# A change to a kernel

A Trainium2 kernel in raw Bass. Each change is traced through the code before it is run; then its result is given, and at the end why.

## The inputs

From the reference program:

~~~python
kernel_name = 'mk_conv_seq_d1_conv_nchw256_r2_398f8d'
_drawn_inputs = setup_inputs
def setup_inputs(seed: int=0):
    np.random.seed(seed)
    _w = jnp.asarray
    def _rec_inputs():
        import jax
        import jax.numpy as jnp
        _gk = jax.random.key(seed)
        x = -0.0002928 + 1 * jax.random.normal(jax.random.fold_in(_gk, 1), (4, 128, 32, 32), jnp.float32)
        return x
    x = _rec_inputs()
    def _L0_conv_setup():
        import jax, jax.numpy as jnp
        import numpy as np
        EPS = 1e-05
        N_GROUPS = 4
        key = jax.random.key(seed)
        ks = jax.random.split(key, 4)
        B, C, H, W = (4, 128, 32, 32)
        x = jax.random.normal(ks[0], (B, C, H, W), dtype=jnp.float32)
        gn_gamma = jnp.ones((C,), dtype=jnp.float32)
        gn_beta = jnp.zeros((C,), dtype=jnp.float32)
        w_qkv = jax.random.normal(ks[1], (3 * C, C), dtype=jnp.float32) / np.sqrt(C)
        b_qkv = jnp.zeros((3 * C,), dtype=jnp.float32)
        w_out = jax.random.normal(ks[2], (C, C), dtype=jnp.float32) / np.sqrt(C)
        b_out = jnp.zeros((C,), dtype=jnp.float32)
        return {'x': x, 'gn_gamma': gn_gamma, 'gn_beta': gn_beta, 'w_qkv': w_qkv, 'b_qkv': b_qkv, 'w_out': w_out, 'b_out': b_out}
    _L0_conv_all = _L0_conv_setup()
    _L0_conv_in = {k: v for k, v in _L0_conv_all.items() if k in ('gn_gamma', 'gn_beta', 'w_qkv', 'b_qkv', 'w_out', 'b_out')}
    del _L0_conv_all
    return {'x': x, 'L0_conv_gn_gamma': _L0_conv_in['gn_gamma'], 'L0_conv_gn_beta': _L0_conv_in['gn_beta'], 'L0_conv_w_qkv': _L0_conv_in['w_qkv'], 'L0_conv_b_qkv': _L0_conv_in['b_qkv'], 'L0_conv_w_out': _L0_conv_in['w_out'], 'L0_conv_b_out': _L0_conv_in['b_out']}
def setup_inputs(seed=0):
    import zlib
    import numpy as np
    out = dict(_drawn_inputs(seed))
    spreads = {'L0_conv_gn_gamma': (1.0, 0.2),
     'L0_conv_gn_beta': (0.0, 0.1),
     'L0_conv_b_qkv': (0.0, 0.1),
     'L0_conv_b_out': (0.0, 0.1)}
    factors = {}
    for name, (base, spread) in spreads.items():
        noise = np.random.default_rng([zlib.crc32(name.encode()), seed]).standard_normal(out[name].shape)
        drawn = base * np.exp(spread * noise) if base else spread * noise
        out[name] = jnp.asarray(drawn.astype(out[name].dtype))
    for name, factor in factors.items():
        out[name] = (out[name] * factor).astype(out[name].dtype)
    return out
~~~

## The kernel

This version passes the check below. Parts that the changes do not touch are left out, as marked.

~~~python
import concourse.bass as bass
from concourse import mybir
from contextlib import ExitStack
def attention_kernel(nc, x, vectors, weights, out):
    fp32 = mybir.dt.float32
    fp32r = mybir.dt.float32r
    ALU = mybir.AluOpType
    ACT = mybir.ActivationFunctionType
    AX = mybir.AxisListType
    BATCHES, C, H, W = x.shape
    N = H * W
    GROUPS = 4
    CG = C // GROUPS
    EPS = 1e-5
    SCALE = float(C) ** -0.5
    HALF = 512
    HALVES = N // HALF
    QUARTER = HALF // 2
    BLOCKS = N // 128
    QB = HALF // 128
    KT = N // 128
    RING = 4
    FIRST = 128
    SPLIT = 640
    JOBS = 5
    Z0, V0, V1, Z1, V2 = range(JOBS)
    JOB_SLOT = {4: Z0, 5: V0, 6: V1, 7: Z1}
    JOB_BANK = {Z0: 0, V0: 1, V1: 0, Z1: 1}
    V_TILES = {V0: (0, 3), V1: (3, 6), V2: (6, 8)}
    V_NO = {V0: 0, V1: 1, V2: 2}
    VW = C + 2
    SQ = 4
    GROUP = QB * N
    GROUPS_OF_FOUR = BATCHES * HALVES
    SWAPPED = range(1, 7)
    LAST = GROUPS_OF_FOUR - 1
    PARTED = {1: "vector", 2: "vector", 3: "gpsimd"}
    HOME = (0, 1, 4, 0, 1, 4, 0)
    HOME_BEFORE = {3: 0, 4: 1, 5: 2, 6: 3}
    DIAGONAL_SLOTS = {"scalar": {7: 0, 8: 1}, "gpsimd": {6: 2, 8: 3}}
    MID_PARTED = ((4, 2, "gpsimd"), (4, 3, "gpsimd"), (5, 1, "vector"), (5, 2, "gpsimd"), (5, 3, "vector"))
    MIX = {n: [(0, 1)] for n in range(4, 10)}
# ... lines 43 to 49 left out
    with ctx:
        def sb(name, shape, dt=fp32):
            return ctx.enter_context(nc.sbuf_tensor(name, shape, dt))
        def ps(name, shape):
            return ctx.enter_context(nc.psum_tensor(name, shape, fp32))
        def sem(name):
            return ctx.enter_context(nc.semaphore(name))
        xs = sb("xs", [C, BATCHES, N])
        vecs = sb("vecs", [C, 6])
        GAMMA, BETA, BQ, BK, BV, BOUT = (vecs[:, i:i + 1] for i in range(6))
        ws = sb("ws", [128, 4, C])
        WQ_T, WK_T, WV, WOUT_T = (ws[:, i, :] for i in range(4))
# ... lines 62 to 70 left out
        wv_out = sb("wv_out", [C, VW])
# ... lines 72 to 96 left out
        with nc.sbuf_tensor("crossed", [128, 5, GROUP], fp32) as crossed:
# ... lines 98 to 104 left out
        scores = ps("scores", [128, 2, N])
        turned = ps("turned", [128, 2, HALF])
        mixed = ps("mixed", [128, 2, HALF])
        DEV, VARIANCE = 400, 416
        setup = scores[:, 1, :]
        last_banks = [scores[:, 0, 0:QUARTER], mixed[:, 1, 0:QUARTER]]
        SET_W, SET_V, SET_OUT, SET_U, SET_S, SET_G, SET_Z = 0, 256, 384, 385, 386, 512, 640
        centred, first_z = z_full[:, 0:FIRST], z_full[:, FIRST:2 * FIRST]
        s_x = [[sem(f"x_loaded_{b}_{h}") for h in range(HALVES if b < 2 else 1)] for b in range(BATCHES)]
        s_w = sem("weights_loaded")
        s_vecs = sem("vectors_loaded")
        s_blank = sem("blank_made")
        s_const = sem("constants_made")
# ... lines 118 to 123 left out
        s_negated = sem("negated_mean_kept")
        s_rstd = sem("rstd_ready")
        s_norm = sem("norm_ready")
        s_bias_product = sem("bias_product_ready")
        s_w_turned = sem("weights_turned")
        s_wqk = sem("turned_weights_copied")
        s_folded = sem("folds_done")
        s_fold = sem("fold_and_its_head_ready")
        s_fold_lo = sem("fold_tail_ready")
        s_setup = sem("setup_vectors_ready")
        s_centred = sem("first_input_centred")
        s_scale = sem("first_scale_ready")
        s_y0 = sem("first_y_pieces_ready")
# ... lines 137 to 144 left out
        s_v0 = sem("first_v_projected")
        s_v = sem("v_ready")
# ... lines 147 to 155 left out
        s_key_bias = sem("key_bias_ready")
# ... lines 157 to 179 left out
        def after(b, i, k):
            return (b, i + k) if i + k < BLOCKS else (b + 1, i + k - BLOCKS)
        def job_count(b, job):
            return JOBS * (b - 1) + job + 1
        def swapped(n):
            return n // QB in SWAPPED
        def turns(n):
            return n if n < QB else n - QB * len(SWAPPED)
        def swaps(group):
            return sum(16 * (SQ * SQ - (SQ if g == 1 else 0)) for g in SWAPPED if g <= group and g % 2 == group % 2)
        def diagonal_square(of, g):
            return crossed[32 * g:32 * g + 32, of, g * N:(g + 1) * N]
        def copy_of_turned(home, n, j):
            return home[:, 4 * j:4 * j + 4, n % QB * 128:(n % QB + 1) * 128]
        def whole_home(group):
            return crossed[:, HOME[group], :].rearrange("p (v q) -> p v q", v=KT)
        def pair_of_tiles(flat, k):
            return flat.rearrange("p (g v q) -> p g v q", g=SQ, v=KT)[:, :, 2 * k:2 * k + 2, :].rearrange("p g v q -> p g (v q)")
        def tile_by_query(flat, k):
            return flat.rearrange("p (g v u c) -> p v u g c", g=SQ, v=KT, u=QB)[:, k, :, :, :]
        def flat(tile):
            return tile.rearrange("p v q -> p (v q)")
        MID_HEADS = [y_hi[:, 0, :], y_lo[:, 0, :], z_hi[:, 0, :], z_lo[:, 0, :], y_hi[:, 0, :]]
        MID_TAILS = {4: pt_hi, 5: tails_5}
        MID_NUMBER = {(group, k): n for n, (group, k, _) in enumerate(MID_PARTED)}
        def mid_tails_made(group, k):
            n = MID_NUMBER[group, k]
            return len([p for p in MID_PARTED[:n + 1] if p[2] == MID_PARTED[n][2]])
        def squares_by_query(head):
            return head.rearrange("p (g q) -> p g q", g=SQ)
        def mid_tail(engine, group, k):
            n = MID_NUMBER[group, k]
            engine.wait_ge(s_mid_heads, n + 1)
            engine.tensor_tensor(pair_of_tiles(flat(MID_TAILS[group]), k), pair_of_tiles(crossed[:, HOME[group], :], k),
                                 squares_by_query(MID_HEADS[n]).bitcast(fp32),
                                 ALU.subtract).then_inc(s_mid_tails[MID_PARTED[n][2]], 1)
        def tails_of_pair(engine, k):
            engine.wait_ge(s_heads, k)
            engine.tensor_tensor(pair_of_tiles(flat(tails_6), k), pair_of_tiles(crossed[:, HOME[6], :], k),
                                 pair_of_tiles(flat(heads_6), k).bitcast(fp32), ALU.subtract).then_inc(s_tails[PARTED[k]], 1)
        def turned_tiles(j):
            return turned[:, j, :].rearrange("p (v q) -> p v q", v=4)
        @block_ctx.sync
        def _(sp):
            def load_halves(b):
                for h in range(HALVES):
                    half = slice(h * HALF, (h + 1) * HALF)
                    sp.dma_start(xs[:, b, half], x_v[b, :, half]).then_inc(s_x[b][h], 16)
# ... lines 228 to 233 left out
            def swap(group):
                sp.wait_ge(s_flipped, QB * group)
                if group in HOME_BEFORE:
                    sp.wait_ge(s_mixed, KT * (HOME_BEFORE[group] + 1))
                for k in range(1 if group == 1 else 0, SQ):
                    for g in (0, 2, 1, 3):
                        t = g ^ k
                        sp.dma_start(crossed[32 * t:32 * t + 32, HOME[group], g * N:(g + 1) * N],
                                     crossed[32 * g:32 * g + 32, 2 + group % 2, t * N:(t + 1) * N]
                                     ).then_inc(s_swapped[group % 2], 16)
            def store(group):
                b, g = group // HALVES, group % HALVES
                sp.wait_ge(s_result, group + 1)
                sp.dma_start(out_v[b, :, g * HALF:(g + 1) * HALF], result[:, g, :]).then_inc(s_stored[g], 16)
# ... lines 248 to 262 left out
        def _(pool):
# ... lines 264 to 275 left out
            def rstd_of(lo, hi, n):
                pool.wait_ge(s_var_eps, n)
                pool.tensor_tensor(rstd[:, lo:hi], var_eps[:, lo:hi], minus_half[:, lo:hi],
                                   ALU.pow).then_inc(s_rstd, 1)
            def y_tail(b, h):
                half = slice(h * HALF, (h + 1) * HALF)
                pool.wait_ge(s_y, b)
                pool.wait_ge(s_y_hi, b)
                pool.tensor_tensor(y_lo[:, b % 2, half], y[:, b % 2, half], y_hi[:, b % 2, half].bitcast(fp32),
                                   ALU.subtract).then_inc(s_y_lo, 1)
            def z_tail(b, h):
                half = slice(h * HALF, (h + 1) * HALF)
                pool.wait_ge(s_z_full, HALVES * (b - 1) + h + 1)
                pool.tensor_tensor(z_lo[:, b % 2, half], z_full[:, :], z_hi[:, b % 2, half].bitcast(fp32),
                                   ALU.subtract).then_inc(s_z_lo, 1)
            def normalised_input(b):
                pool.wait_ge(s_norm, b + 1)
                if b >= 2:
                    pool.wait_ge(s_pj, job_count(b - 1, Z0))
                pool.tensor_scalar(y[:, b % 2, :], xs[:, b, :], norm_a[:, b:b + 1], norm_b[:, b:b + 1],
                                   ALU.mult, ALU.add).then_inc(s_y, 1)
            def residual(group):
                b, g = group // HALVES, group % HALVES
                pool.wait_ge(s_biased, group + 1)
                pool.tensor_tensor(result[:, g, :], result[:, g, :], xs[:, b, g * HALF:(g + 1) * HALF],
                                   ALU.add).then_inc(s_result, 1)
            def normalise(b, i):
                pool.wait_ge(s_inv, BLOCKS * b + i + 1)
                pool.tensor_scalar(probs[:, i % RING, :], probs[:, i % RING, :], inv_sum[:, i:i + 1], 1.0,
                                   ALU.mult, ALU.mult).then_inc(s_probs, 1)
# ... lines 306 to 322 left out
            for b in range(BATCHES):
                for i in range(BLOCKS):
# ... lines 325 to 349 left out
                    if BLOCKS * b + i in DIAGONAL_SLOTS["gpsimd"]:
                        g = DIAGONAL_SLOTS["gpsimd"][BLOCKS * b + i]
                        pool.wait_ge(s_flipped, QB)
                        pool.wait_ge(s_probs, BLOCKS * b + i + 3)
                        pool.wait_ge(s_rstd, 3 if i == 0 else 2)
                        pool.wait_ge(s_z_lo, 2 if i == 0 else 1)
                        pool.tensor_copy(diagonal_square(HOME[1], g), diagonal_square(3, g)).then_inc(s_diagonal["gpsimd"], 1)
                        pool.wait_ge(s_diagonal["gpsimd"], len([n for n in DIAGONAL_SLOTS["gpsimd"] if n <= BLOCKS * b + i]))
# ... lines 358 to 361 left out
        def _(act):
            def y_head(b):
                act.wait_ge(s_y, b)
                act.activation(y_hi[:, b % 2, :], y[:, b % 2, :], ACT.Copy).then_inc(s_y_hi, 1)
            def value_copy(b, job, bank):
                lo, hi = V_TILES[job]
                if b >= 2:
                    act.wait_ge(s_mixed, KT * (HALVES * (b - 1) - 1) + hi)
                tiles = bank[:, 0:(hi - lo) * VW].rearrange("p (t c) -> p t c", c=VW)[:, :, 0:C]
                if b == BATCHES - 1:
                    act.activation(v_hi[:, lo:hi, :], tiles, ACT.Copy).then_inc(s_v_hi, 1)
                if b == BATCHES - 2:
                    act.activation(mid_v_hi[:, lo:hi, :], tiles, ACT.Copy).then_inc(s_mid_v_hi, 1)
                act.activation(v[:, b % 2, lo:hi, :], tiles, ACT.Copy).then_inc(s_v, 1)
            def projection_copy(b, job, bank):
                act.wait_ge(s_pj, job_count(b, job))
                if job in V_TILES:
                    value_copy(b, job, bank)
                    return
                half = slice(0, HALF) if job == Z0 else slice(HALF, N)
                act.activation(z_hi[:, b % 2, half], bank, ACT.Identity, bias=z_bias[:, :]).then_inc(s_z_hi, 1)
                h = 0 if job == Z0 else 1
                if h or b >= 2:
                    act.wait_ge(s_z_lo, HALVES * (b - 1) + h)
                act.activation(z_full[:, :], bank, ACT.Identity, bias=z_bias[:, :]).then_inc(s_z_full, 1)
            def exponentials(b, i):
                act.wait_ge(s_max, BLOCKS * b + i + 1)
                freed = BLOCKS * b + i - RING
                if freed >= 0 and swapped(freed):
                    act.wait_ge(s_flipped, freed - QB + 1)
                elif freed >= 0:
                    act.wait_ge(s_turned, 2 * (turns(freed) + 1))
                act.activation(probs[:, i % RING, :], scores[:, i % 2, :], ACT.Exp,
                               bias=neg_max[:, i:i + 1], scale=-1.0, accum_out=row_sum[:, i:i + 1]).then_inc(s_exp, 1)
            def turned_copy(n):
                group = n // QB
                if group == LAST:
                    act.wait_ge(s_mixed, KT * 5)
                act.wait_ge(s_turned, 2 * turns(n) + 1)
                if group != LAST:
                    act.activation(copy_of_turned(whole_home(group), n, 0), turned_tiles(0), ACT.Copy).then_inc(s_copied[0], 1)
                    return
                for j in range(2):
                    act.wait_ge(s_turned, 2 * turns(n) + j + 1)
                    act.activation(copy_of_turned(pt_hi, n, j), turned_tiles(j), ACT.Copy).then_inc(s_turned_hi, 1)
            def biased_result(group):
                b, g = group // HALVES, group % HALVES
                act.wait_ge(s_mixed, KT * (group + 1))
                if b >= 1:
                    act.wait_ge(s_stored[g], 16 * b)
                act.activation(result[:, g, :], mixed[:, g, :], ACT.Identity,
                               bias=out_bias[:, :]).then_inc(s_biased, 1)
            def mid_head(group, k):
                n = MID_NUMBER[group, k]
                act.wait_ge(s_swapped[group % 2], swaps(group))
                if n == 4:
                    act.wait_ge(s_mixed, KT * 5)
                act.activation(squares_by_query(MID_HEADS[n]), pair_of_tiles(crossed[:, HOME[group], :], k),
                               ACT.Copy).then_inc(s_mid_heads, 1)
            act.wait_ge(s_w_turned, 1)
            act.activation(wqk[:, :, :], setup[:, SET_W:SET_W + 2 * C].rearrange("p (t c) -> p t c", c=C),
                           ACT.Copy).then_inc(s_wqk, 1)
            act.wait_ge(s_folded, 1)
            act.activation(fold_hi[:, :], setup[:, SET_G:SET_G + C], ACT.Copy, scale=-SCALE).then_inc(s_fold, 1)
            act.activation(fold[:, :], setup[:, SET_G:SET_G + C], ACT.Copy, scale=-SCALE).then_inc(s_fold, 1)
            act.activation(z_bias[:, :], setup[:, SET_Z:SET_Z + 1], ACT.Copy, scale=-SCALE).then_inc(s_setup, 1)
            act.wait_ge(s_centred, 1)
            act.wait_ge(s_scale, 1)
            act.activation(y_hi[:, 0, 0:FIRST], centred, ACT.Identity, scale=norm_a[:, 0:1],
                           bias=BETA).then_inc(s_y0_hi, 1)
            act.wait_ge(s_z0, 1)
            act.wait_ge(s_setup, 1)
            act.activation(first_z, mixed[:, 1, 0:FIRST], ACT.Identity, bias=z_bias[:, :]).then_inc(s_z0_full, 1)
            act.wait_ge(s_norm, 1)
            act.activation(y_hi[:, 0, FIRST:SPLIT], xs[:, 0, FIRST:SPLIT], ACT.Identity, scale=norm_a[:, 0:1],
                           bias=norm_b[:, 0:1]).then_inc(s_y0_hi, 1)
            act.wait_ge(s_folded, 2)
            act.activation(wv_out[:, 0:C], setup[:, SET_V:SET_V + C], ACT.Copy).then_inc(s_setup, 1)
            act.activation(wv_out[:, C:C + 1], setup[:, SET_U:SET_U + 1], ACT.Copy, scale=SCALE).then_inc(s_setup, 1)
            act.activation(y_hi[:, 0, SPLIT:N], xs[:, 0, SPLIT:N], ACT.Identity, scale=norm_a[:, 0:1],
                           bias=norm_b[:, 0:1]).then_inc(s_y0_hi, 1)
            act.activation(bias_score[:, :], setup[:, SET_S:SET_S + 1], ACT.Copy, scale=SCALE).then_inc(s_setup, 1)
            act.activation(out_bias[:, :], setup[:, SET_OUT:SET_OUT + 1], ACT.Identity, bias=BOUT).then_inc(s_setup, 1)
            act.wait_ge(s_z0, 2)
            act.activation(z_hi[:, 0, FIRST:HALF], turned[:, 0, FIRST:HALF], ACT.Identity,
                           bias=z_bias[:, :]).then_inc(s_z0_hi, 1)
            def first_values(job, bank):
                act.wait_ge(s_v0, V_NO[job] + 1)
                value_copy(0, job, bank)
            first_values(V0, turned[:, 1, :])
            exponentials(0, 0)
            act.wait_ge(s_z0, 3)
            act.activation(z_hi[:, 0, HALF:N], mixed[:, 1, :], ACT.Identity,
                           bias=z_bias[:, :]).then_inc(s_z0_hi, 1)
            exponentials(0, 1)
            for b in range(BATCHES):
                last = b + 1 == BATCHES
                for i in range(BLOCKS):
# ... lines 460 to 482 left out
                    if BLOCKS * b + i in DIAGONAL_SLOTS["scalar"]:
                        g = DIAGONAL_SLOTS["scalar"][BLOCKS * b + i]
                        act.wait_ge(s_flipped, QB)
                        act.activation(diagonal_square(HOME[1], g), diagonal_square(3, g),
                                       ACT.Copy).then_inc(s_diagonal["scalar"], 1)
            act.wait_ge(s_swapped[0], swaps(6))
            for k in PARTED:
                act.activation(pair_of_tiles(flat(heads_6), k), pair_of_tiles(crossed[:, HOME[6], :], k),
                               ACT.Copy).then_inc(s_heads, 1)
        @block_ctx.vector
        def _(dve):
            steps_done = [0]
            def step(ins):
                steps_done[0] += 1
                ins.then_inc(s_step, 1)
            def half_stats(b, h):
                dve.wait_ge(s_x[b][h if b < 2 else 0], 16)
                step(dve.bn_stats(stats[:, b * HALVES + h, :], xs[:, b, h * HALF:(h + 1) * HALF]))
            def channel_stats(lo, hi):
                dve.wait_ge(s_step, steps_done[0])
                for b in range(lo, hi):
                    dve.bn_aggr(mean_var[:, b, :], stats[:, b * HALVES:(b + 1) * HALVES, :]
                                .rearrange("p a k -> p (a k)")).then_inc(s_means, 1)
            def channel_spreads(lo, hi, sums):
                dve.wait_ge(s_gmean, hi)
                dve.wait_ge(s_means, hi)
                for b in range(lo, hi):
                    deviation = sums[:, DEV + b:DEV + b + 1]
                    dve.scalar_tensor_tensor(out=spread[:, b:b + 1], in0=deviation, scalar=deviation,
                                             in1=mean_var[:, b, 1:2], op0=ALU.mult, op1=ALU.add).then_inc(s_spread, 1)
            def negated_means(lo, hi, sums):
                for b in range(lo, hi):
                    dve.tensor_tensor(negated_mean[:, b:b + 1], sums[:, DEV + b:DEV + b + 1], mean_var[:, b, 0:1],
                                      ALU.subtract).then_inc(s_negated, 1)
            def variances(lo, hi, n, sums):
                dve.wait_ge(s_gvar, n)
                dve.tensor_scalar(var_eps[:, lo:hi], sums[:, VARIANCE + lo:VARIANCE + hi], EPS, None,
                                  ALU.add).then_inc(s_var_eps, 1)
            def coefficients(lo, hi, n):
                dve.wait_ge(s_rstd, n)
                dve.wait_ge(s_negated, hi)
                step(dve.tensor_scalar(norm_a[:, lo:hi], rstd[:, lo:hi], GAMMA, None, ALU.mult))
                dve.wait_ge(s_step, steps_done[0])
                for b in range(lo, hi):
                    dve.tensor_scalar(norm_b[:, b:b + 1], negated_mean[:, b:b + 1], norm_a[:, b:b + 1], BETA,
                                      ALU.mult, ALU.add).then_inc(s_norm, 1)
            def value_tiles(job, bank):
                lo, hi = V_TILES[job]
                return bank[:, 0:(hi - lo) * VW].rearrange("p (t c) -> p t c", c=VW)
            def key_biases(b, job, bank):
                lo, hi = V_TILES[job]
                dve.tensor_scalar(key_bias[:, b % 2, lo:hi], value_tiles(job, bank)[:, :, C], bias_score[:, :], None,
                                  ALU.add).then_inc(s_key_bias, 1)
            def projection_vectors(b, job, bank):
                dve.wait_ge(s_v, 3 * b + V_NO[job] + 1)
                if b == BATCHES - 1:
                    lo, hi = V_TILES[job]
                    dve.wait_ge(s_v_hi, V_NO[job] + 1)
                    dve.tensor_tensor(v_lo[:, lo:hi, :], value_tiles(job, bank)[:, :, 0:C],
                                      v_hi[:, lo:hi, :].bitcast(fp32), ALU.subtract).then_inc(s_v_lo, 1)
                if b == BATCHES - 2:
                    lo, hi = V_TILES[job]
                    dve.wait_ge(s_mid_v_hi, V_NO[job] + 1)
                    dve.tensor_tensor(mid_v_lo[:, lo:hi, :], value_tiles(job, bank)[:, :, 0:C],
                                      mid_v_hi[:, lo:hi, :].bitcast(fp32), ALU.subtract).then_inc(s_mid_v_lo, 1)
# ... lines 548 to 551 left out
                if job == V2 and b + 1 < BATCHES:
                    variances(b + 1, b + 2, b + 2, bank)
            def first_z_tail(n, bank, lo, hi):
                dve.wait_ge(s_z0_hi, n)
                dve.scalar_tensor_tensor(out=z_lo[:, 0, lo:hi], in0=bank, scalar=z_bias[:, :],
                                         in1=z_hi[:, 0, lo:hi].bitcast(fp32), op0=ALU.add,
                                         op1=ALU.subtract).then_inc(s_z0_lo, 1)
            def maximum(b, i):
                n = BLOCKS * b + i
                if n == 0:
                    dve.wait_ge(s_scores, 1)
                    dve.tensor_reduce(first_max[:, :], scores[:, 0, :], AX.X, ALU.min).then_inc(s_first_max, 1)
                    first_z_tail(1, turned[:, 0, FIRST:HALF], FIRST, HALF)
                    dve.wait_ge(s_setup, 5)
                    first_key_biases(V0, turned[:, 1, :])
                    dve.wait_ge(s_key_bias, 1)
                    dve.wait_ge(s_first_max, 1)
                    dve.tensor_scalar(neg_max[:, 0:1], first_max[:, :], key_bias[:, 0, 0:1], key_bias[:, 0, 0:1],
                                      ALU.subtract, ALU.add).then_inc(s_max, 1)
                    return
                dve.wait_ge(s_key_bias, 3 * b + min(i // 3, 2) + 1)
                dve.wait_ge(s_scores, n + 1)
                dve.tensor_scalar(scores[:, i % 2, :], scores[:, i % 2, :], key_bias[:, b % 2, i:i + 1], None,
                                  ALU.subtract, ALU.min, accum_out=neg_max[:, i:i + 1]).then_inc(s_max, 1)
            def inverse_sum(b, i):
                dve.wait_ge(s_exp, BLOCKS * b + i + 1)
                dve.reciprocal(inv_sum[:, i:i + 1], row_sum[:, i:i + 1]).then_inc(s_inv, 1)
            def turned_copy(n):
                group = n // QB
                if group != LAST:
                    dve.wait_ge(s_turned, 2 * turns(n) + 2)
                    dve.tensor_copy(copy_of_turned(whole_home(group), n, 1), turned_tiles(1)).then_inc(s_copied[1], 1)
                    return
                dve.wait_ge(s_swapped[1], swaps(5))
                for j in range(2):
                    dve.wait_ge(s_turned_hi, 2 * (turns(n) - QB) + j + 1)
                    dve.tensor_tensor(copy_of_turned(pt_lo, n, j), turned_tiles(j),
                                      copy_of_turned(pt_hi, n, j).bitcast(fp32), ALU.subtract).then_inc(s_copied[j], 1)
            def flip(n):
                group, u = n // QB, n % QB
                dve.wait_ge(s_probs, n + 1)
                if group > 2:
                    dve.wait_ge(s_swapped[group % 2], swaps(group - 2))
                if n == 3 * QB:
                    dve.wait_ge(s_diagonal["scalar"], 2)
                    dve.wait_ge(s_diagonal["gpsimd"], 2)
                dve.transpose(crossed[:, 2 + group % 2, :].rearrange("p (tv u c) -> p tv u c", u=QB, c=32)[:, :, u, :],
                              probs[:, n % RING, :].rearrange("p (v t r) -> p t v r", t=SQ, r=32)
                              ).then_inc(s_flipped, 1)
            def results(group):
                b, g = group // HALVES, group % HALVES
                dve.wait_ge(s_mixed, KT * (LAST + 1))
                if b >= 1:
                    dve.wait_ge(s_stored[g], 16 * b)
                dve.scalar_tensor_tensor(out=result[:, g, :], in0=mixed[:, g, :], scalar=out_bias[:, :],
                                         in1=xs[:, b, g * HALF:(g + 1) * HALF], op0=ALU.add,
                                         op1=ALU.add).then_inc(s_result, 1)
            def last_results(h):
                part = slice(h * QUARTER, (h + 1) * QUARTER)
                dve.wait_ge(s_mixed, KT * (LAST + 2) if h else KT * LAST + 2)
                if h == 0:
                    dve.wait_ge(s_result, LAST - 1)
                    dve.wait_ge(s_stored[1], 16 * (BATCHES - 1))
                dve.scalar_tensor_tensor(out=result[:, 1, part], in0=last_banks[h], scalar=out_bias[:, :],
                                         in1=xs[:, BATCHES - 1, HALF + h * QUARTER:HALF + (h + 1) * QUARTER],
                                         op0=ALU.add, op1=ALU.add).then_inc(s_result, 1)
# ... lines 618 to 631 left out
            dve.wait_ge(s_centred, 1)
            dve.tensor_scalar(y[:, 0, 0:FIRST], centred, norm_a[:, 0:1], BETA, ALU.mult, ALU.add).then_inc(s_y0, 1)
            dve.scalar_tensor_tensor(out=norm_b[:, 0:1], in0=negated_mean[:, 0:1],
                                     scalar=norm_a[:, 0:1], in1=BETA, op0=ALU.mult, op1=ALU.add).then_inc(s_norm, 1)
            dve.wait_ge(s_norm, 1)
            dve.tensor_scalar(y[:, 0, FIRST:SPLIT], xs[:, 0, FIRST:SPLIT], norm_a[:, 0:1], norm_b[:, 0:1],
                              ALU.mult, ALU.add).then_inc(s_y0, 1)
            half_stats(1, 0)
            for k, piece in enumerate((slice(0, FIRST), slice(FIRST, SPLIT))):
                dve.wait_ge(s_y0, k + 1)
                dve.wait_ge(s_y0_hi, k + 1)
                dve.tensor_tensor(y_lo[:, 0, piece], y[:, 0, piece], y_hi[:, 0, piece].bitcast(fp32),
                                  ALU.subtract).then_inc(s_y0_lo, 1)
            half_stats(1, 1)
            channel_stats(1, 2)
            def first_key_biases(job, bank):
                dve.wait_ge(s_v, V_NO[job] + 1)
                key_biases(0, job, bank)
            maximum(0, 0)
            channel_spreads(1, 2, mixed[:, 0, :])
            negated_means(1, 2, mixed[:, 0, :])
            maximum(0, 1)
            inverse_sum(0, 0)
            variances(1, 2, 2, mixed[:, 0, :])
            first_z_tail(2, mixed[:, 1, :], HALF, N)
            for b in range(BATCHES):
                last = b + 1 == BATCHES
                for i in range(BLOCKS):
                    ahead = after(b, i, 2)
                    if ahead[0] < BATCHES:
                        maximum(*ahead)
                    if b == 0 and i < 4:
                        inverse_sum(0, i + 1)
                    if b == 0 and i == 0:
                        coefficients(1, 2, 2)
# ... lines 667 to 695 left out
        def _(pe):
            def group_means(lo, hi, sums):
                pe.wait_ge(s_means, hi)
                pe.matmul(sums[:, DEV + lo:DEV + hi], centring[:, :], mean_var[:, lo:hi, 0],
                          start=True, stop=True).then_inc(s_gmean, 1)
            def group_variances(lo, hi, sums):
                pe.wait_ge(s_spread, hi)
                pe.matmul(sums[:, VARIANCE + lo:VARIANCE + hi], group_mean[:, :], spread[:, lo:hi],
                          start=True, stop=True).then_inc(s_gvar, 1)
            def values(b, job, bank):
                lo, hi = V_TILES[job]
                for t in range(lo, hi):
                    mm = pe.matmul(bank[:, (t - lo) * VW:(t - lo) * VW + C + 1], y[:, b % 2, t * 128:(t + 1) * 128],
                                   wv_out[:, 0:C + 1], start=True, stop=True)
                return mm
            def projection(b, job, bank):
                if job == Z0 and b == 1:
                    pe.wait_ge(s_copied[0], QB)
                elif job == Z0:
                    pe.wait_ge(s_negated, b + 1)
                elif job == V0 and b == 1:
                    pe.wait_ge(s_copied[1], QB)
                elif job == V0:
                    pe.wait_ge(s_z_full, HALVES * (b - 1))
                elif job == V1:
                    pe.wait_ge(s_z_full, HALVES * (b - 1) + 1)
                elif job == Z1:
                    pe.wait_ge(s_key_bias, 3 * b + 1)
                elif b == 1:
                    pe.wait_ge(s_key_bias, 3)
                else:
                    pe.wait_ge(s_biased, HALVES * (b - 1))
                if job in V_TILES:
                    pe.wait_ge(s_y, b)
                    if job == V1 and b + 1 < BATCHES:
                        group_means(b + 1, b + 2, bank)
                    if job == V2 and b + 1 < BATCHES:
                        group_variances(b + 1, b + 2, bank)
                    mm = values(b, job, bank)
                else:
                    half = slice(0, HALF) if job == Z0 else slice(HALF, N)
                    pe.wait_ge(s_y_lo, HALVES * (b - 1) + (1 if job == Z0 else 2))
                    pe.wait_ge(s_y_hi, b)
                    pe.matmul(bank, fold_hi[:, :], y_hi[:, b % 2, half], start=True, stop=False)
                    pe.matmul(bank, fold_hi[:, :], y_lo[:, b % 2, half], start=False, stop=False)
                    mm = pe.matmul(bank, fold_lo[:, :], y_hi[:, b % 2, half], start=False, stop=True)
                mm.then_inc(s_pj, 1)
            halves = [slice(h * HALF, (h + 1) * HALF) for h in range(HALVES)]
            def block_scores(b, i):
                n = BLOCKS * b + i
                if b > 0 and i == 0:
                    pe.wait_ge(s_z_lo, HALVES * (b - 1) + 1)
                    pe.wait_ge(s_y_lo, HALVES * b)
                if b > 0 and i == QB:
                    pe.wait_ge(s_z_lo, HALVES * b)
                if b == 0 and i == QB:
                    pe.wait_ge(s_z0_lo, 2)
                if n >= 2:
                    pe.wait_ge(s_exp, n - 1)
                query = slice(i * 128, (i + 1) * 128)
                to = [scores[:, i % 2, half] for half in halves]
                for h in range(HALVES):
                    pe.matmul(to[h], z_hi[:, b % 2, query], y_hi[:, b % 2, halves[h]], start=True, stop=False)
                    pe.matmul(to[h], z_hi[:, b % 2, query], y_lo[:, b % 2, halves[h]], start=False, stop=False)
                if n == 1:
                    pe.wait_ge(s_z0_lo, 1)
                for h in range(HALVES):
                    mm = pe.matmul(to[h], z_lo[:, b % 2, query], y_hi[:, b % 2, halves[h]], start=False, stop=True)
                mm.then_inc(s_scores, 1)
            def turn(n):
                pe.wait_ge(s_probs, n + 1)
                for j in range(2):
                    if n > 0:
                        pe.wait_ge(s_copied[j], turns(n))
                    if n == QB * LAST and j == 0:
                        pe.wait_ge(s_key_bias, 3 * BATCHES - 1)
                    if n == QB * LAST and j == 1:
                        pe.wait_ge(s_z_full, HALVES * (BATCHES - 1))
                    for k in range(4):
                        key = (j * 4 + k) * 128
                        mm = pe.transpose(turned[:, j, k * 128:(k + 1) * 128],
                                          probs[:, n % RING, key:key + 128], ident[:, :])
                    mm.then_inc(s_turned, 1)
            tiles_mixed = [0] * GROUPS_OF_FOUR
            def mix(group, count):
                b, g = group // HALVES, group % HALVES
                bank = mixed[:, g, :]
                for k in range(tiles_mixed[group], tiles_mixed[group] + count):
                    if k == 0:
                        if group >= 2:
                            pe.wait_ge(s_biased, group - 1)
                        if group == 0:
                            pe.wait_ge(s_key_bias, 3)
                        elif g == 1 and b + 1 < BATCHES:
                            pe.wait_ge(s_key_bias, 3 * (b + 2))
                            if b + 2 < BATCHES:
                                pe.wait_ge(s_var_eps, b + 3)
                        pe.wait_ge(s_v, 3 * (b + 1))
                        if group in SWAPPED:
                            pe.wait_ge(s_swapped[g], swaps(group))
# ... lines 796 to 820 left out
                    else:
                        mm = pe.matmul(bank, v[:, b % 2, k, :], whole_home(group)[:, k, :], start=first, stop=final)
                    mm.then_inc(s_mixed, 1)
                tiles_mixed[group] += count
            def mix_last(h):
# ... lines 826 to 833 left out
                for k in range(KT):
# ... lines 835 to 839 left out
                    pe.matmul(bank, v_lo[:, k, :], head, start=False,
                              stop=k == KT - 1).then_inc(s_mixed, 1)
            def keep_warm(count):
                for _ in range(count):
                    pe.matmul(scores[:, 0, 0:128], blank[:, :], blank[:, :], start=True, stop=True)
            pe.wait_ge(s_blank, 1)
            keep_warm(10)
            pe.wait_ge(s_const, 6 + GROUPS)
            group_means(0, 1, mixed[:, 1, :])
            pe.wait_ge(s_w, 16)
            pe.transpose(setup[:, SET_W:SET_W + C], WQ_T, ident[:, :])
            pe.transpose(setup[:, SET_W + C:SET_W + 2 * C], WK_T, ident[:, :]).then_inc(s_w_turned, 1)
            group_variances(0, 1, mixed[:, 0, :])
            keep_warm(2)
            pe.wait_ge(s_wqk, 1)
            pe.wait_ge(s_vecs, 16)
            pe.matmul(setup[:, SET_G:SET_G + C], wqk[:, 0, :], wqk[:, 1, :], start=True, stop=True)
            pe.matmul(setup[:, SET_Z:SET_Z + 1], wqk[:, 1, :], BQ, start=True, stop=True).then_inc(s_folded, 1)
            pe.matmul(setup[:, SET_U:SET_U + 1], wqk[:, 0, :], BK, start=True, stop=True)
            pe.matmul(setup[:, SET_V:SET_V + C], WV, WOUT_T, start=True, stop=True)
            pe.matmul(setup[:, SET_OUT:SET_OUT + 1], WOUT_T, BV, start=True, stop=True)
            pe.wait_ge(s_bias_product, 1)
            pe.matmul(setup[:, SET_S:SET_S + 1], ones[:, :], bias_product[:, :], start=True, stop=True).then_inc(s_folded, 1)
            first = slice(0, FIRST)
            left = slice(FIRST, HALF)
            to = [scores[:, 0, half] for half in halves]
            pe.wait_ge(s_fold, 2)
            pe.wait_ge(s_y0, 1)
            pe.matmul(mixed[:, 1, first], fold[:, :], y[:, 0, first], start=True, stop=True).then_inc(s_z0, 1)
            keep_warm(2)
            pe.wait_ge(s_z0_full, 1)
            pe.wait_ge(s_y0, 2)
            pe.matmul(to[0], first_z, y[:, 0, halves[0]], start=True, stop=True)
            pe.wait_ge(s_y0_rest, 1)
            pe.matmul(to[1], first_z, y[:, 0, halves[1]], start=True, stop=True).then_inc(s_scores, 1)
            pe.wait_ge(s_y0_hi, 2)
            pe.wait_ge(s_fold_lo, 1)
            pe.matmul(turned[:, 0, left], fold_hi[:, :], y_hi[:, 0, left], start=True, stop=False)
            pe.matmul(turned[:, 0, left], fold_lo[:, :], y_hi[:, 0, left], start=False, stop=False)
            pe.wait_ge(s_y0_lo, 2)
            pe.matmul(turned[:, 0, left], fold_hi[:, :], y_lo[:, 0, left], start=False, stop=True).then_inc(s_z0, 1)
            pe.wait_ge(s_setup, 3)
            values(0, V0, turned[:, 1, :]).then_inc(s_v0, 1)
            pe.wait_ge(s_norm, 1)
            group_means(1, 2, mixed[:, 0, :])
            pe.wait_ge(s_setup, 5)
            pe.wait_ge(s_y0_hi, 3)
            pe.wait_ge(s_y0_lo_rest, 1)
            pe.wait_ge(s_z0_hi, 1)
            block_scores(0, 1)
            pe.wait_ge(s_negated, 2)
            group_variances(1, 2, mixed[:, 0, :])
            pe.matmul(mixed[:, 1, :], fold_hi[:, :], y_hi[:, 0, halves[1]], start=True, stop=False)
            pe.matmul(mixed[:, 1, :], fold_hi[:, :], y_lo[:, 0, halves[1]], start=False, stop=False)
            pe.matmul(mixed[:, 1, :], fold_lo[:, :], y_hi[:, 0, halves[1]], start=False, stop=True).then_inc(s_z0, 1)
            pe.wait_ge(s_y0_rest, 1)
            for b in range(BATCHES):
                last = b + 1 == BATCHES
                for i in range(BLOCKS):
                    ahead = after(b, i, 2)
                    if ahead[0] < BATCHES:
                        block_scores(*ahead)
                    if b == 0 and i == 0:
                        pe.wait_ge(s_key_bias, 1)
                    if not swapped(BLOCKS * b + i):
                        turn(BLOCKS * b + i)
                    if b == 0 and i == 0:
                        pe.wait_ge(s_z0_lo, 2)
                        values(0, V1, mixed[:, 1, :]).then_inc(s_v0, 1)
                    if b == 0 and i == 1:
                        pe.wait_ge(s_norm, 2)
                        values(0, V2, mixed[:, 0, :]).then_inc(s_v0, 1)
                    if i == 0 and b > 0:
                        projection(b, V2, mixed[:, 1, :])
                    if i in JOB_SLOT and not last:
                        projection(b + 1, JOB_SLOT[i], turned[:, JOB_BANK[JOB_SLOT[i]], :])
                    for group, count in MIX.get(BLOCKS * b + i, []):
                        mix(group, count)
# ... lines 918 to 921 left out
_N = 'L0_conv_'
def kernel(**inputs):
# ... lines 924 to 937 left out
    for name, a in (("x", x), ("vectors", vectors), ("weights", weights)):
        arrays[f"in_{name}_dram"] = a
        args.append(nc.dram_tensor(f"in_{name}_dram", a.shape, _mybir.dt.from_np(a.dtype), kind="ExternalInput").ap())
    args.append(nc.dram_tensor("out_0_dram", x.shape, _mybir.dt.float32, kind="ExternalOutput").ap())
# ... lines 942 to 945 left out
~~~

## The check

Each version is built for the chip and then run in the instruction-level simulator with its race detector on. The run must end, and the outputs must be finite and agree with the reference within bounds. A version can fail by a data race, a semaphore race, a deadlock, NaN or inf, wrong values, a read of memory that it has not written, or a refusal by the build. The simulator fills memory that was never written with NaN and refuses most reads of bytes that still belong to an earlier tile.

## Change 1, to the kernel above

~~~diff
--- before.py
+++ after.py
@@ -108,7 +108,7 @@
         DEV, VARIANCE = 400, 416
         setup = scores[:, 1, :]
         last_banks = [scores[:, 0, 0:QUARTER], mixed[:, 1, 0:QUARTER]]
-        SET_W, SET_V, SET_OUT, SET_U, SET_S, SET_G, SET_Z = 0, 256, 384, 385, 386, 512, 640
+        SET_W, SET_OUT, SET_U, SET_S, SET_G, SET_Z = 0, 384, 385, 386, 512, 640
         centred, first_z = z_full[:, 0:FIRST], z_full[:, FIRST:2 * FIRST]
         s_x = [[sem(f"x_loaded_{b}_{h}") for h in range(HALVES if b < 2 else 1)] for b in range(BATCHES)]
         s_w = sem("weights_loaded")
@@ -127,6 +127,7 @@
         s_bias_product = sem("bias_product_ready")
         s_w_turned = sem("weights_turned")
         s_wqk = sem("turned_weights_copied")
+        s_value_weights = sem("value_weights_multiplied")
         s_folded = sem("folds_done")
         s_fold = sem("fold_and_its_head_ready")
         s_fold_lo = sem("fold_tail_ready")
@@ -421,6 +422,8 @@
             act.wait_ge(s_w_turned, 1)
             act.activation(wqk[:, :, :], setup[:, SET_W:SET_W + 2 * C].rearrange("p (t c) -> p t c", c=C),
                            ACT.Copy).then_inc(s_wqk, 1)
+            act.wait_ge(s_value_weights, 1)
+            act.activation(wv_out[:, 0:C], turned[:, 0, 0:C], ACT.Copy).then_inc(s_setup, 1)
             act.wait_ge(s_folded, 1)
             act.activation(fold_hi[:, :], setup[:, SET_G:SET_G + C], ACT.Copy, scale=-SCALE).then_inc(s_fold, 1)
             act.activation(fold[:, :], setup[:, SET_G:SET_G + C], ACT.Copy, scale=-SCALE).then_inc(s_fold, 1)
@@ -429,15 +432,14 @@
             act.wait_ge(s_scale, 1)
             act.activation(y_hi[:, 0, 0:FIRST], centred, ACT.Identity, scale=norm_a[:, 0:1],
                            bias=BETA).then_inc(s_y0_hi, 1)
+            act.wait_ge(s_folded, 2)
+            act.activation(wv_out[:, C:C + 1], setup[:, SET_U:SET_U + 1], ACT.Copy, scale=SCALE).then_inc(s_setup, 1)
             act.wait_ge(s_z0, 1)
-            act.wait_ge(s_setup, 1)
+            act.wait_ge(s_setup, 2)
             act.activation(first_z, mixed[:, 1, 0:FIRST], ACT.Identity, bias=z_bias[:, :]).then_inc(s_z0_full, 1)
             act.wait_ge(s_norm, 1)
             act.activation(y_hi[:, 0, FIRST:SPLIT], xs[:, 0, FIRST:SPLIT], ACT.Identity, scale=norm_a[:, 0:1],
                            bias=norm_b[:, 0:1]).then_inc(s_y0_hi, 1)
-            act.wait_ge(s_folded, 2)
-            act.activation(wv_out[:, 0:C], setup[:, SET_V:SET_V + C], ACT.Copy).then_inc(s_setup, 1)
-            act.activation(wv_out[:, C:C + 1], setup[:, SET_U:SET_U + 1], ACT.Copy, scale=SCALE).then_inc(s_setup, 1)
             act.activation(y_hi[:, 0, SPLIT:N], xs[:, 0, SPLIT:N], ACT.Identity, scale=norm_a[:, 0:1],
                            bias=norm_b[:, 0:1]).then_inc(s_y0_hi, 1)
             act.activation(bias_score[:, :], setup[:, SET_S:SET_S + 1], ACT.Copy, scale=SCALE).then_inc(s_setup, 1)
@@ -561,13 +563,13 @@
                 if n == 0:
                     dve.wait_ge(s_scores, 1)
                     dve.tensor_reduce(first_max[:, :], scores[:, 0, :], AX.X, ALU.min).then_inc(s_first_max, 1)
-                    first_z_tail(1, turned[:, 0, FIRST:HALF], FIRST, HALF)
                     dve.wait_ge(s_setup, 5)
                     first_key_biases(V0, turned[:, 1, :])
                     dve.wait_ge(s_key_bias, 1)
                     dve.wait_ge(s_first_max, 1)
                     dve.tensor_scalar(neg_max[:, 0:1], first_max[:, :], key_bias[:, 0, 0:1], key_bias[:, 0, 0:1],
                                       ALU.subtract, ALU.add).then_inc(s_max, 1)
+                    first_z_tail(1, turned[:, 0, FIRST:HALF], FIRST, HALF)
                     return
                 dve.wait_ge(s_key_bias, 3 * b + min(i // 3, 2) + 1)
                 dve.wait_ge(s_scores, n + 1)
@@ -645,13 +647,13 @@
             half_stats(1, 1)
             channel_stats(1, 2)
             def first_key_biases(job, bank):
-                dve.wait_ge(s_v, V_NO[job] + 1)
+                dve.wait_ge(s_v0, V_NO[job] + 1)
                 key_biases(0, job, bank)
             maximum(0, 0)
             channel_spreads(1, 2, mixed[:, 0, :])
             negated_means(1, 2, mixed[:, 0, :])
+            inverse_sum(0, 0)
             maximum(0, 1)
-            inverse_sum(0, 0)
             variances(1, 2, 2, mixed[:, 0, :])
             first_z_tail(2, mixed[:, 1, :], HALF, N)
             for b in range(BATCHES):
@@ -702,12 +704,14 @@
                 pe.wait_ge(s_spread, hi)
                 pe.matmul(sums[:, VARIANCE + lo:VARIANCE + hi], group_mean[:, :], spread[:, lo:hi],
                           start=True, stop=True).then_inc(s_gvar, 1)
-            def values(b, job, bank):
+            def values(b, job, bank, done=0):
                 lo, hi = V_TILES[job]
-                for t in range(lo, hi):
-                    mm = pe.matmul(bank[:, (t - lo) * VW:(t - lo) * VW + C + 1], y[:, b % 2, t * 128:(t + 1) * 128],
-                                   wv_out[:, 0:C + 1], start=True, stop=True)
+                for t in range(lo + done, hi):
+                    mm = value_tile(b, t, bank, t - lo)
                 return mm
+            def value_tile(b, t, bank, place):
+                return pe.matmul(bank[:, place * VW:place * VW + C + 1], y[:, b % 2, t * 128:(t + 1) * 128],
+                                 wv_out[:, 0:C + 1], start=True, stop=True)
             def projection(b, job, bank):
                 if job == Z0 and b == 1:
                     pe.wait_ge(s_copied[0], QB)
@@ -849,6 +853,7 @@
             pe.wait_ge(s_w, 16)
             pe.transpose(setup[:, SET_W:SET_W + C], WQ_T, ident[:, :])
             pe.transpose(setup[:, SET_W + C:SET_W + 2 * C], WK_T, ident[:, :]).then_inc(s_w_turned, 1)
+            pe.matmul(turned[:, 0, 0:C], WV, WOUT_T, start=True, stop=True).then_inc(s_value_weights, 1)
             group_variances(0, 1, mixed[:, 0, :])
             keep_warm(2)
             pe.wait_ge(s_wqk, 1)
@@ -856,7 +861,6 @@
             pe.matmul(setup[:, SET_G:SET_G + C], wqk[:, 0, :], wqk[:, 1, :], start=True, stop=True)
             pe.matmul(setup[:, SET_Z:SET_Z + 1], wqk[:, 1, :], BQ, start=True, stop=True).then_inc(s_folded, 1)
             pe.matmul(setup[:, SET_U:SET_U + 1], wqk[:, 0, :], BK, start=True, stop=True)
-            pe.matmul(setup[:, SET_V:SET_V + C], WV, WOUT_T, start=True, stop=True)
             pe.matmul(setup[:, SET_OUT:SET_OUT + 1], WOUT_T, BV, start=True, stop=True)
             pe.wait_ge(s_bias_product, 1)
             pe.matmul(setup[:, SET_S:SET_S + 1], ones[:, :], bias_product[:, :], start=True, stop=True).then_inc(s_folded, 1)
@@ -866,7 +870,9 @@
             pe.wait_ge(s_fold, 2)
             pe.wait_ge(s_y0, 1)
             pe.matmul(mixed[:, 1, first], fold[:, :], y[:, 0, first], start=True, stop=True).then_inc(s_z0, 1)
-            keep_warm(2)
+            pe.wait_ge(s_setup, 3)
+            value_tile(0, 0, turned[:, 1, :], 0)
+            keep_warm(1)
             pe.wait_ge(s_z0_full, 1)
             pe.wait_ge(s_y0, 2)
             pe.matmul(to[0], first_z, y[:, 0, halves[0]], start=True, stop=True)
@@ -878,8 +884,7 @@
             pe.matmul(turned[:, 0, left], fold_lo[:, :], y_hi[:, 0, left], start=False, stop=False)
             pe.wait_ge(s_y0_lo, 2)
             pe.matmul(turned[:, 0, left], fold_hi[:, :], y_lo[:, 0, left], start=False, stop=True).then_inc(s_z0, 1)
-            pe.wait_ge(s_setup, 3)
-            values(0, V0, turned[:, 1, :]).then_inc(s_v0, 1)
+            values(0, V0, turned[:, 1, :], done=1).then_inc(s_v0, 1)
             pe.wait_ge(s_norm, 1)
             group_means(1, 2, mixed[:, 0, :])
             pe.wait_ge(s_setup, 5)
~~~

### Trace

**1. The hunks.**
- H1: drops `SET_V`; the other offsets in `setup` (`scores[:, 1, :]`) are unchanged.
- H2: adds the semaphore `s_value_weights`.
- H3: ACT waits for `s_value_weights` 1, copies `turned[:, 0, 0:C]` to `wv_out[:, 0:C]`, and increments `s_setup`.
- H4: the `wv_out[:, C:C+1]` copy and its `s_folded` 2 wait move before `first_z`; the `first_z` wait goes from `s_setup` 1 to 2.
- H5: DVE `first_z_tail(1, ...)` moves after the `neg_max[:, 0:1]` instruction.
- H6: `first_key_biases` waits on `s_v0` instead of `s_v`; `inverse_sum(0, 0)` moves before `maximum(0, 1)`.
- H7: `values` gains `done`; `value_tile` is split out.
- H8: PE matmul `WV`, `WOUT_T` into `turned[:, 0, 0:C]`, incrementing `s_value_weights`.
- H9: the old matmul into `SET_V` goes.
- H10: PE waits for `s_setup` 3, runs V0 tile 0 into `turned[:, 1, :]`, then `keep_warm(1)`.
- H11: the later `s_setup` 3 wait goes; V0 runs with `done=1`.

**2. Banks.** A bank holds 512 fp32 columns per partition. `scores` [128, 2, 1024] takes four banks, `turned` two, `mixed` two, eight in all. `setup` columns 0 to 511 form one bank (W, OUT, U, S) and 512 to 1023 another (G, Z). `turned[:, 0]` and `turned[:, 1]` are separate banks.

**3. The count of `s_setup`.** Only ACT increments it in the printed lines. New order: 1 is `wv_out[:, 0:C]`, 2 is `z_bias`, 3 is `wv_out[:, C:C+1]`, 4 is `bias_score`, 5 is `out_bias`. Does each waiter still get what it needs? `first_z` reads `z_bias` and waits for 2, which matches. PE waits for 3 before reading `wv_out[:, 0:C+1]`, which covers increments 1 and 3. The waits for 5 on DVE and PE still mean all five.

**4. H8 and H3, bank `turned[:, 0]`.** The matmul reads `ws` behind `pe.wait_ge(s_w, 16)`. It writes columns 0 to 127 with the increment attached, and ACT reads them behind `s_value_weights` 1. The operands are legal: SBUF in, PSUM out, then an ACT copy from PSUM to SBUF. The next PE write to that bank is `turned[:, 0, left]`. It sits behind `pe.wait_ge(s_setup, 3)`, so the ACT read has completed by then. PE waits for `s_wqk` only after issuing the matmul, so H3 forms no cycle.

**5. H4, the earlier read of `SET_U` (column 385).** It is behind `s_folded` 2, which the `SET_S` matmul raises, the last PE write into that bank during setup. Is there a cycle? `s_folded` 2 needs `s_bias_product` 1, whose producer is not printed. PE issues the `s_z0` 1 matmul after the `SET_S` matmul, and ACT already waited for `s_z0` 1 at this point. The only added demand is therefore none beyond what `s_z0` 1 implied.

**6. H10.** PE waits for `s_setup` 3. ACT reaches increment 3 after `s_centred`, `s_scale` and `s_folded` 2, and before `act.wait_ge(s_z0, 1)`. None of these needs a PE instruction placed after the new wait. `value_tile(0, 0, ...)` reads `y[:, 0, 0:128]`, written by DVE behind `s_y0` 1, which PE waited for three lines above. It writes columns 0 to 128 of `turned[:, 1]`.

**7. H7 and H11, the loop by hand.** V0 is (0, 3) and `VW` is 130. With `done=1`, t runs 1 and 2, at places 1 and 2: columns 130 to 258 and 260 to 388. They read `y` columns 128 to 383, covered by `pe.wait_ge(s_y0, 2)`. Each matmul has `start=True, stop=True`. The Trainium skill, "PSUM — Partial Sum Buffer", says such a matmul clears bits and not data, so tile 0 survives. The Trainium skill, "TensorE: Matmul & The Clock Gate", says matmuls complete in program order, so the `s_v0` increment on tile 2 covers tile 0. The removed `s_setup` 3 wait is replaced by the earlier one. Calls with `done=0` behave as before.

**8. H5.** PE `block_scores(0, 1)` waits for `s_z0_lo` 1, now raised after `neg_max`. That instruction needs `s_setup` 5, `s_v0` 1 and `s_first_max` 1, all produced before PE reaches `block_scores(0, 1)`. `first_z_tail` still reads bank `turned[:, 0]` behind `s_z0_hi` 1, after the ACT read of the same bank. The order there is intact.

**9. H6, the swap of `inverse_sum(0, 0)`.** It waits for `s_exp` 1. `exponentials(0, 0)` needs `s_max` 1, already raised, and follows `first_values(V0)`, which needs `s_v0` 1. Neither depends on `maximum(0, 1)`, so DVE is released.

**10. H6, the changed wait in `first_key_biases`.** Two engines read bank `turned[:, 1]` for V0.
- ACT: `act.wait_ge(s_v0, V_NO[job] + 1)`, then `act.activation(v[:, b % 2, lo:hi, :], tiles, ACT.Copy).then_inc(s_v, 1)`. It reads columns 0 to 127, 130 to 257 and 260 to 387 on all 128 partitions.
- DVE: `key_biases` reads `value_tiles(job, bank)[:, :, C]`, columns 128, 258 and 388, on all 128 partitions.

Before the change DVE waited for `s_v` 1, the completion of the ACT copy. Now both wait for `s_v0` 1 only. Does another wait order them? The DVE waits before the read are `s_scores` 1 and `s_setup` 5. Increment 5 is `out_bias`, which ACT issues two activations before the value copy, so it orders nothing about that copy. The ACT waits before the copy are `s_z0` 2 and `s_v0` 1, both from PE. The first ACT wait on DVE after that is `s_max` 1 in `exponentials(0, 0)`, which comes after the copy.

Both engines are thus released by one PE increment onto one bank. The Trainium skill, "PSUM — Partial Sum Buffer", states that two engines in the same bank and quadrant collide even when both read and even at disjoint columns, and that colliding readers get wrong data. This pair is an unordered bank conflict.

**11. The next write to that bank.** `turn(0)` transposes into `turned[:, 1]`. PE waits for `s_key_bias` 1, which no longer implies the ACT copy has finished. `turn` also waits for `s_probs` 1, which follows `s_inv` 1 and `s_exp` 1. That exponential comes after the value copy on ACT's FIFO queue, so this write stays behind the copy by that chain.

**12. V1 and V2.** The calls of `first_key_biases` for these jobs lie in left-out lines. If they exist as the function suggests, the same pairing recurs on the `mixed` banks, later than the V0 case; the forecast does not rest on them.

**13. Weighing.** The semaphore counts agree, no cycle appears in the printed lines, and every moved read has its writer ordered before it. The one fault shown is in step 10: the missing order between the ACT value copy and the DVE key-bias read of `turned[:, 1]` holds on every schedule. The bytes are disjoint and both accesses are reads, so a pass remains possible if the detector tracks bytes alone, but the check counts PSUM bank conflicts as races. The version is expected to fail by a data race at the first `key_biases` of batch 0.

Verdict before the run: it fails with a data race (chance of passing: 12 in 100).

### Result

The version failed with a data race.

~~~text
PsumBankConflict: PSUM bank conflict (core 0): Activation READ(turned) and the earlier DVE READ(turned) both use PSUM bank 5, partitions 0-31, and nothing orders them: the earlier instruction is DVE instruction #19 and engine Activation is only synchronized with DVE instructions through #15.
Prior Instruction I-646 : DVE TensorScalarPtr wait:S[first_v_projected]>=1 out=[dt.float32@key_bias_set:[[16, 128], [1, 3]]] in=[dt.float32@turned_set+640:[[1024, 128], [130, 3]], dt.float32@bias_score_set:[[1, 128], [1, 1]]] op0=AluOpType.add reverse0=False op1=AluOpType.bypass reverse1=False apply_transpose=False is_tensor_scalar_addr=False is_scalar_tensor_tensor=False is_tensor_tensor_scan=False negate_second_output=False  update:S[key_bias_ready]++1
Current Instruction I-379 : ACT Activation wait:S[first_v_projected]>=1 out=[dt.float32@v_set:[[2048, 128], [1, 384]]] in=[dt.float32@turned_set+512:[[1024, 128], [130, 3], [1, 128]], 0, 1, 0] func=ActivationFunctionType.Copy  update:S[v_ready]++1
~~~

## Trying a fix

Step 10 found it. DVE #19 (I-646) is its `key_biases`, ACT's I-379 its value copy; both wait only for `first_v_projected` 1, and ACT knows DVE through #15. The wait on `s_v` must return, which also mends the likely V1 and V2 calls.

~~~diff
--- before.py
+++ after.py
@@ -648,5 +648,5 @@
             channel_stats(1, 2)
             def first_key_biases(job, bank):
-                dve.wait_ge(s_v0, V_NO[job] + 1)
+                dve.wait_ge(s_v, V_NO[job] + 1)
                 key_biases(0, job, bank)
             maximum(0, 0)
~~~

The key-bias read again follows the ACT copy of the same bank, for every job of the helper. No cycle arises: the V0 copy needs `s_z0` 2 and `s_v0` 1, which PE raises before `block_scores(0, 1)`, and ACT waits for `s_max` 1 only after the copy. The moved `first_z_tail` and `inverse_sum` stay behind their producers. A fault hidden in left-out lines is the remaining risk, so a pass is likely. Chance of passing: 90 in 100.

The patched version passed the check.

The pass confirms that the restored `s_v` wait cures the fault: DVE again reads the bank after the ACT copy; the patched version was not run on a chip. It gives up the overlap that the change wanted between these two reads, and keeps the rest of the change. "must return" is too strong: holding the V0 copy until `s_key_bias` 1 would order this pair too. The V1 and V2 calls were a guess at left-out lines.

## Why change 1 failed

The deciding rule is the one that step 10 takes from the page on PSUM: two engines on one bank and quadrant collide even when both read and the columns are disjoint. In the original kernel the `s_v` wait held DVE until the ACT copy had completed. By the same page, a chip would be harmed when the two reads overlap: `PSUM_COLLISION`, status 1004, and mostly wrong read data. No chip run is shown.

The trace in hindsight. Step 10 decided the case. The result settles the doubt in step 13: the detector tracks banks, not bytes alone.

Step 8 overstates one point: `s_first_max` 1 is raised by DVE, and no printed wait holds PE for it before `block_scores(0, 1)`. The instruction that raises it waits for `s_scores` 1, which PE raises earlier, so there is still no cycle.

In the patched version `s_key_bias` 1 again implies that the ACT copy has finished, so `turn(0)` is held behind the copy by that wait as well as by the chain in step 11.

To carry over. When a wait on another reader's completion is swapped for a wait on the producing matmul, list every engine that this one increment releases. Check that no two engines, released by it or by another increment, touch the same PSUM bank and quadrant without an order between them, reads and disjoint columns included.
